# A change to a kernel

A Trainium2 kernel in raw Bass. Each change is traced through the code before it is run; then its result is given, and at the end why.

## The inputs

The reference program's inputs, by name, type and shape:

~~~text
x: float32 [3125, 256]
src: int32 [53125]
dst: int32 [53125]
L0_gnn_W1: float32 [256, 1024]
L0_gnn_b1: float32 [1024]
L0_gnn_g1: float32 [1024]
L0_gnn_beta1: float32 [1024]
L0_gnn_W2: float32 [1024, 512]
L0_gnn_b2: float32 [512]
L0_gnn_g2: float32 [512]
L0_gnn_beta2: float32 [512]
L0_gnn_W3: float32 [512, 256]
L0_gnn_b3: float32 [256]
L0_gnn_g3: float32 [256]
L0_gnn_beta3: float32 [256]
L0_mix_w_qkv: float32 [768, 256, 5]
L0_mix_bn_gamma: float32 [768]
L0_mix_bn_beta: float32 [768]
L0_mix_w_dw: float32 [768, 1, 5]
L0_mix_w_pw: float32 [768, 32, 1]
L0_mix_w_res: float32 [256, 512, 1]
L0_mix_b_res: float32 [256]
L0_ffn_attention_mask: float32 [8, 1, 1, 128]
L0_ffn_wr: float32 [256, 1]
L0_ffn_br: float32 [1]
L0_ffn_w1: float32 [256, 1024]
L0_ffn_b1: float32 [1024]
L0_ffn_w2: float32 [1024, 256]
L0_ffn_b2: float32 [256]
~~~

## The kernel

This version passes the check below. Parts that the changes do not touch are left out, as marked.

~~~python
from contextlib import ExitStack
import numpy as np
import concourse.bass as bass
from concourse import mybir
F32 = mybir.dt.float32
F16 = mybir.dt.float16
BF16 = mybir.dt.bfloat16
I32 = mybir.dt.int32
ALU = mybir.AluOpType
ACT = mybir.ActivationFunctionType
AX = mybir.AxisListType.X
N = 3125
E = 53125
P = 125
T = N // P
G = 5
D = 256
D1, D2, D3 = 1024, 512, 256
CW = G * P + 1
CH = CW // 2
NC = T // G
EC = 512
ER = -(-E // EC)
EQ = 4
HALO = 40
EW = EC + 2 * HALO
NWIN = -(-E // HALO)
EB = 32
# ... lines 29 to 33 left out
SHIFTS = 10
ROUNDS_EQ = HALO // SHIFTS
EQW = EC + HALO
KSEL = N // 2 - 1
EPS = 1e-5
F16_TOP = 32000.0
X_SCALE = 2048.0
BALL = float(np.float32(1.0 - 1e-5))
RMAX = float(np.arctanh(np.float64(np.float32(1.0 - 1e-5))))
ROUND = 1.5 * 2 ** 23
NT = 6
# ... lines 45 to 48 left out
RING = 4
XHAT = 256.0
HEAD = 5
LOOPS = (T - HEAD) // RING
FANNED = P // 16 * 16
# ... lines 54 to 65 stand in the diff
AFTER = {name: n + 1 for names in (ACT_MILESTONES, DVE_MILESTONES) for n, name in enumerate(names)}
class Steps:
    def __init__(self, eng, sem):
        self.eng, self.sem, self.base, self.k = eng, sem, 0, 0
    def did(self, ins):
        ins.then_inc(self.sem, 1)
        self.k += 1
    def settle(self):
        self.eng.wait_ge(self.sem, self.base + self.k)
    def enter(self, i, per):
        self.outer, self.per = self.k, per
        self.base, self.k = i * per + self.outer, 0
    def leave(self, times):
        assert self.k == self.per, (self.k, self.per)
        self.base, self.k = 0, self.outer + times * self.per
def free(ap, offset, dims):
    return bass.AP(ap.tensor, ap.offset + offset, [list(ap.ap[0])] + [list(d) for d in dims])
# ... lines 83 to 85 left out
def _build(ctx, nc, a, out, scratch):
    counts_dram, w_dram = scratch["counts"], scratch["w"]
    def sb(name, shape, dt):
        return ctx.enter_context(nc.sbuf_tensor(name, shape, dt))
    sems = {}
    def sem(name):
        if name not in sems:
            sems[name] = ctx.enter_context(nc.semaphore(name))
        return sems[name]
    def milestone(name):
        return sem("act_milestones" if name in ACT_MILESTONES else "dve_milestones")
    psum = ctx.enter_context(nc.psum_tensor("psum", [128, 8, 512], F32))
    rows = sb("rows", [128, T * D], F32)
    acc = sb("acc", [128, T * D], F32)
    big = sb("big", [128, 12800], F32)
# ... lines 101 to 104 left out
    scr = sb("scr", [128, 15328], F32)
    ident = sb("ident", [128, 128], F32)
    ones = sb("ones", [128, 128], F32)
    ident16 = sb("ident16", [128, 128], F16)
# ... lines 109 to 111 left out
    def take(region, n):
        t = {"scr": scr, "col": col, "wm": wm, "big": big}[region]
        o = at[region]
        at[region] = o + n
        assert at[region] <= t.shape[1], (region, at[region])
        return t[:, o:o + n]
    x_rows = rows[:P, :].rearrange("p (t d) -> p t d", t=T)
    x2 = rows[:P, :].bitcast(F16).rearrange("p (t h d) -> p t h d", t=T, h=2)
    accv = acc[:P, :].rearrange("p (t d) -> p t d", t=T)
    zv = accv
# ... lines 122 to 141 left out
    wq = take("wm", 2 * 768).rearrange("p (k n) -> p k n", k=2)
    wp = take("wm", NT * 128).rearrange("p (m n) -> p m n", m=NT)
    wres = take("wm", 4 * D).rearrange("p (k n) -> p k n", k=4)
    b1r, b2r, b3r = wm[:P, 0:1024], wm[:P, 1024:1536], wm[:P, 1536:1792]
    g3r, be3r = wm[:P, 1792:2048], wm[:P, 2048:2304]
    fb2r, wrr = wm[:P, 2304:2560], wm[:P, 2560:2816]
# ... lines 148 to 150 left out
    xbuf = take("scr", G * D)[:P].rearrange("p (t d) -> p t d", t=G)
    gram = take("scr", 512).rearrange("p (k n) -> p k n", k=2)
# ... lines 153 to 155 left out
    gw = scr[:, 0:2 * 768].rearrange("p (k n) -> p k n", k=2)
# ... lines 157 to 161 left out
    esrc = take("scr", EW)[:ER]
    ekey = take("scr", EW)[:ER]
    edp = take("scr", EW)[:ER]
    edt = take("scr", EW)[:ER]
    wkey = take("scr", EW)[:ER]
    fwd = take("scr", EC)[:ER]
# ... lines 168 to 188 stand in the diff
    nT16[1] = take("scr", 2 * CW)
    nT16 = [x.bitcast(F16).rearrange("p (n c) -> p n c", n=4) for x in nT16]
    be2w = take("scr", 512)[:P]
    at["scr"] = 0
    pre = [take("scr", 1024)[:P] for _ in range(2)]
    xT = take("scr", 8 * P).rearrange("p (k q) -> p k q", k=8)
# ... lines 195 to 212 left out
    stats = c_(T * 6)[:P].rearrange("p (t s) -> p t s", t=T)
    mv = c_(T * 2)[:P].rearrange("p (t s) -> p t s", t=T)
    rstd, dinv, ca, cb, cc, cd = (c_(T)[:P] for _ in range(6))
    dx, d2in, d2out, d3in, d3out = (c_(T)[:P] for _ in range(5))
    st2 = c_(12)[:P].rearrange("p (a s) -> p a s", a=2)
    st3, st4, mv3, mv4 = c_(6)[:P], c_(6)[:P], c_(2)[:P], c_(2)[:P]
    rs3, rs4, root3, root4 = (c_(1)[:P] for _ in range(4))
    mv2, rs2, root2 = c_(2)[:P], c_(1)[:P], c_(1)[:P]
# ... lines 221 to 228 stand in the diff
    ss1 = c_(4)
    bound = c_(8)
    w1_scale, w1_back, gw2_scale, gw2_back = (c_(1) for _ in range(4))
    y_scale, y_back, h2_scale = (c_(T)[:P] for _ in range(3))
# ... lines 233 to 238 left out
    flagf, flagi = c_(1), c_(1).bitcast(I32)
    wv, brc = (c_(T)[:P] for _ in range(2))
# ... lines 241 to 243 left out
    group_of, least_tile = c_(1)[:ER], c_(1)[:ER]
    tiles25 = c_(T)
# ... lines 246 to 252 stand in the diff
        return psum[:p, b, o:o + n]
    def turned(b, n):
        return psum[:, b, :].bitcast(F16)[:, 0:n * (P + 1)].rearrange("p (n q) -> p n q", n=n)[:, :, 0:P]
    def pair(i, p=128):
        return psum[:p, 2 * i:2 * i + 2, 0:CH]
# ... lines 258 to 269 left out
    def _(sp):
        def load(dst, src, name):
            sp.dma_start(dst, src).then_inc(sem(name), 16)
# ... lines 273 to 289 left out
        sp.wait_ge(sem("blocks_cleared"), 1)
        for b in range(4):
            load(wp[32 * b:32 * b + 32, :, 32 * b:32 * b + 32], a["wpw"][b], "mixw_loaded")
        for dst, name in ((g1c, "g1"), (be1c, "be1"), (fb1c, "fb1"), (g2c, "g2"), (be2c, "be2")):
# ... lines 294 to 296 left out
        sp.wait_ge(milestone("flag_ready"), AFTER["flag_ready"])
        far = sp.value_load(flagi[0:1, 0:1], min_val=0, max_val=1)
        with sp.If(far > 0):
            with sp.Fori(1, NWIN) as w:
                for side in (0, 1):
                    sp.wait_ge(sem("window_used"), w * 2 + (side - 1))
                    for dst, name in ((esrc_i, "src_pad"), (edst_i, "dst_pad")):
                        o = PADE - HALO + (w * HALO if side == 0 else w * (-HALO))
                        sp.dma_start(dst, bass.AP(a[name].tensor, o, [[EC, ER], [1, EW]])).then_inc(
# ... lines 306 to 313 stand in the diff
            sp.wait_ge(sem("landed"), groups)
        def fetch(t, s):
            load_rows(ring[s], counts_dram[t].rearrange("p (t q) -> p t q", t=T), f"ring_loaded{s}")
        def fetch_x(t, s):
            sp.dma_start(xslot[s], xd[:, bass.ds(t, 1), :].rearrange("p o d -> p (o d)")).then_inc(
                sem(f"xslot{s}_loaded"), 16)
        for layer in range(3):
            base = layer * T
            for t in range(HEAD):
                if base + t >= RING:
                    sp.wait_ge(sem("agg_done"), base + t - RING + 1)
                if layer == 0:
# ... lines 326 to 337 stand in the diff
                    sp.wait_ge(sem("fx_done"), 1)
                    fetch_x(t, 0)
            if layer == 1:
                sp.wait_ge(sem("h2_done"), T)
                load(f1, a["f1"].rearrange("(k p) n -> p k n", p=128), "ffnw_loaded")
                load(f2, a["f2"].rearrange("(k p) n -> p k n", p=128), "ffnw_loaded")
            with sp.Fori(0, LOOPS) as i:
                for k in range(HEAD, HEAD + RING):
                    sp.wait_ge(sem("agg_done"), i * RING + (base + k - RING + 1))
# ... lines 347 to 349 left out
                    if layer == 0:
                        sp.wait_ge(sem("fx_done"), i * RING + (k - RING + 1))
                        fetch_x(i * RING + k, k % RING)
        sp.wait_ge(milestone("router_done"), AFTER["router_done"])
        sp.wait_ge(sem("agg_done"), 3 * T)
        sp.dma_start(w_dram.rearrange("(p t) -> p t", t=T), wv).then_inc(sem("w_stored"), 16)
        sp.wait_ge(sem("w_stored"), 16)
        load_rows(wall, bass.AP(w_dram.tensor, 0, [[0, P], [1, N]]), "wall_loaded")
        od = out.rearrange("(t p) d -> p t d", p=P)
        with sp.Fori(0, NC) as i:
            sp.wait_ge(sem("final_done"), i * G + G)
            for lo, hi in PARTS_OF_ROWS:
                sp.dma_start(od[lo:hi, bass.ds(i * G, G), :], accv[lo:hi, bass.ds(i * G, G), :]).then_inc(
                    sem("stored"), 16)
        sp.wait_ge(sem("stored"), ROWS_IN * NC)
    @block.gpsimd
    def _(pool):
        done = Steps(pool, sem("pool_steps"))
        pool.memset(wb[:P, 0:3072], 0.0).then_inc(sem("zi_ready"), 1)
        pool.memset(eps, EPS).then_inc(sem("eps_ready"), 1)
        done.did(pool.memset(pool_pause, 0.0))
        pool.memset(eps_x, EPS / XHAT ** 2).then_inc(sem("eps_ready"), 1)
        pool.memset(wp[:, :, :], 0.0).then_inc(sem("blocks_cleared"), 1)
        done.did(pool.memset(ident[:, :], 0.0))
        done.did(pool.memset(ones[:, :], 1.0))
        done.did(pool.memset(kones[:, :], 0.0))
        done.settle()
        pool.affine_select(out=ident[:, :], in_=ident[:, :], compare_op=ALU.not_equal, fill=1.0, base=0,
                           pattern=[[-1, 128]], channel_multiplier=1).then_inc(sem("ident_ready"), 1)
        pool.wait_ge(sem("ident_ready"), 1)
# ... lines 380 to 386 stand in the diff
        pool.iota(group_of, pattern=[[0, 1]], base=0, channel_multiplier=1,
                  allow_small_or_imprecise_dtypes=True).then_inc(sem("iota_ready"), 1)
        pool.wait_ge(sem("ident_ready"), 2)
        pool.memset(free(zT, P * G, [[NC * CW, 2], [CW, NC], [1, 1]]), 0.0).then_inc(sem("ident_ready"), 1)
        pool.wait_ge(sem("ident_ready"), 3)
        pool.wait_ge(sem("zi_ready"), 1)
        pool.tensor_copy(zi[:, (T - 1) * P:T * P], ident[:P, 0:P]).then_inc(sem("zi_ready"), 1)
        pool.wait_ge(sem("counts_cleared"), ROWS_IN * T)
        pool.wait_ge(milestone("edges_ready"), AFTER["edges_ready"])
        pool.wait_ge(milestone("value_kept"), AFTER["value_kept"])
# ... lines 397 to 412 left out
        pool.wait_ge(sem("k_done"), 4 * NC)
        pool.memset(tri[:, :], 0.0).then_inc(sem("tri"), 1)
        pool.wait_ge(sem("tri"), 1)
        pool.affine_select(out=tri[:, :], in_=tri[:, :], compare_op=ALU.is_ge, fill=1.0, base=0,
                           pattern=[[-1, 128]], channel_multiplier=1).then_inc(sem("tri"), 1)
        pool.wait_ge(sem("rows1_ready"), T)
        pool.memset(free(nT16[1], P * G, [[CW, 4], [1, 1]]), 0.0).then_inc(sem("npad_done"), 1)
# ... lines 420 to 426 stand in the diff
        pool.wait_ge(milestone("fscale_done"), AFTER["fscale_done"])
        pieces = [(wa[:, c * 512:(c + 1) * 512], f1s[:, c], 0) for c in range(4)]
        pieces += [(wb[:, c * 512:(c + 1) * 512], f2s[:, c], 1) for c in range(4)]
        for c, (raw, kept, which) in enumerate(pieces):
# ... lines 431 to 435 left out
            pool.tensor_tensor(kept[:, 1, :], temp, kept[:, 0, :], ALU.subtract).then_inc(sem("fpiece_done"), 1)
            pool.wait_ge(sem("fpiece_done"), c + 1)
        def stage_rows(c):
# ... lines 439 to 445 left out
            pool.tensor_tensor(stage16[c % 2][:, 1], stage, stage16[c % 2][:, 0], ALU.subtract).then_inc(
# ... lines 447 to 466 left out
        done.did(dve.scalar_tensor_tensor(out=key, in0=esrc, scalar=float(N), in1=edp,
                                          op0=ALU.mult, op1=ALU.add))
        done.settle()
        done.did(dve.scalar_tensor_tensor(out=key, in0=est, scalar=float(P * (N - 1)), in1=key,
                                          op0=ALU.mult, op1=ALU.add))
        done.did(dve.scalar_tensor_tensor(out=edp, in0=edt, scalar=-float(P), in1=edp, op0=ALU.mult, op1=ALU.add))
# ... lines 473 to 483 left out
    def _(dve):
        done = Steps(dve, sem("dve_steps"))
        def layernorm_stats(src, width, n, t):
# ... lines 487 to 491 left out
            dve.bn_aggr(mv2, st2[:, 0:parts, :]).then_inc(sem(f"var{n}_done"), 1)
# ... lines 493 to 504 left out
        done.did(dve.scalar_tensor_tensor(out=bwd, in0=mid, scalar=float(N), in1=bwd, op0=ALU.is_lt, op1=ALU.mult))
        done.settle()
        done.did(dve.tensor_tensor(fwd, fwd, bwd, ALU.max))
        done.settle()
        dve.tensor_reduce(flagf[:ER], fwd, AX, ALU.max).then_inc(milestone("flag_part"), 1)
        dve.wait_ge(sem("flag_sum"), 1)
# ... lines 511 to 516 stand in the diff
                dve.wait_ge(sem("alike_used"), r - 1)
            dve.tensor_tensor(alike[r % 2], free(ekey, 0, [[0, SHIFTS], [1, EQW]]),
# ... lines 519 to 531 stand in the diff
                for side in (0, 1):
                    fs = sem("far_steps")
                    per = KEY_STEPS + 3 * (EC // EB)
                    inner = Steps(dve, fs)
                    inner.base = w * (2 * per) + (side - 2) * per
# ... lines 537 to 547 left out
        done.did(dve.scalar_tensor_tensor(out=bwd, in0=bwd, scalar=2.0e7, in1=free(ekey, HALO, [[1, EC]]),
                                          op0=ALU.mult, op1=ALU.add))
        done.settle()
        dve.tensor_scalar(bwd, bwd, 2.0e7, None, ALU.min).then_inc(milestone("index_ready"), 1)
        dve.scalar_tensor_tensor(out=fwd, in0=fwd, scalar=1.0, in1=self_, op0=ALU.add, op1=ALU.add).then_inc(
# ... lines 553 to 556 left out
        dve.tensor_copy(eidx[:, :].rearrange("p (r g) -> p r g", g=EQ), at_r).then_inc(milestone("edges_ready"), 1)
# ... lines 558 to 560 left out
        done.did(dve.tensor_scalar(group_of, group_of, ROUND, ROUND, ALU.add, ALU.subtract))
        done.settle()
        done.did(dve.tensor_scalar(group_of, group_of, 1.0, None, ALU.add))
        done.settle()
        dve.tensor_scalar(reach, tiles25[:ER], least_tile, group_of, ALU.is_ge, ALU.mult).then_inc(
# ... lines 566 to 655 stand in the diff
        last.then_inc(milestone("wp_done"), 1)
        dve.wait_ge(sem("bnsum_done"), 1)
        dve.tensor_scalar(tmp6, bank(3, 128, NT), 1.0 / N, None, ALU.mult).then_inc(milestone("bnvar_done"), 1)
        done.did(dve.tensor_scalar(bnt, bank(3, 128, NT, 16), 1.0 / N, None, ALU.mult))
        done.settle()
        dve.wait_ge(milestone("bnroot_done"), AFTER["bnroot_done"])
        done.did(dve.reciprocal(tmp6, tmp6))
        done.settle()
        done.did(dve.tensor_tensor(bns, tmp6, bng, ALU.mult))
        done.settle()
# ... lines 666 to 672 stand in the diff
        for L, width in ((0, D1), (1, D2)):
            o = 3 * L
# ... lines 675 to 689 left out
        for back, scale, src in ((w1_back, w1_scale, w1_back), (gw2_back, gw2_scale, bound[:, 1:2])):
# ... lines 691 to 719 left out
        for c in range(NC):
            hT = hTs[c % 2]
            for m in range(NT):
                dve.wait_ge(sem("s_done"), c * NT + (m + 1))
# ... lines 724 to 746 left out
                dve.tensor_tensor(q, q, tdiv, ALU.mult).then_inc(sem("o_done"), 1)
                dve.wait_ge(sem("o_done"), c * 4 + (n + 1))
# ... lines 749 to 755 stand in the diff
            done.settle()
            for j in range(G):
                t = c * G + j
                dve.tensor_tensor(x2[:, t, 1, :], xbuf[:, j, :], x2[:, t, 0, :], ALU.subtract).then_inc(
# ... lines 760 to 773 left out
        done.did(dve.tensor_scalar(f4, f4, BALL, None, ALU.min))
# ... lines 775 to 781 stand in the diff
            dve.tensor_scalar(hbuf[:, 0:width], bank(7, P, width), scale[:, bass.ds(t, 1)], None,
                              ALU.mult).then_inc(sem(f"hbuf{layer}_done"), 1)
            dve.wait_ge(sem(f"hi{layer}_done"), t + 1)
            dve.tensor_tensor(tile[:, t, 1, :], hbuf[:, 0:width], tile[:, t, 0, :], ALU.subtract).then_inc(
                sem(f"lo{layer}_done"), 1)
        def sum_rows(t, b):
# ... lines 788 to 791 left out
            dve.tensor_tensor(y16[:, 1, :], ysum, y16[:, 0, :], ALU.subtract).then_inc(sem("ylo_done"), 1)
# ... lines 793 to 796 left out
        def rows2_sum(t):
            dve.wait_ge(sem("h2_done"), t + 1)
            dve.wait_ge(sem("lo2_done"), t)
            dve.tensor_tensor(hbuf, bank(7, P, D2), be2w, ALU.add).then_inc(sem("hbuf2_done"), 1)
# ... lines 801 to 843 left out
        def step2(t, b, first=False, last=False):
# ... lines 845 to 875 left out
        def step3(t, b, first=False):
# ... lines 877 to 907 left out
        done.did(dve.reciprocal(g_scale, g_back))
        done.did(dve.tensor_tensor(out_back, g_back, f_back[:, 1:2], ALU.mult))
        dve.reciprocal(f_scale, f_back).then_inc(milestone("fscale_done"), 1)
        STEP3 = 10
        dve.wait_ge(sem("be3_added"), T)
        dve.wait_ge(sem("lo3_done"), T)
        for t in range(HEAD):
            step3(t, t % 2, first=t == 0)
        with dve.Fori(0, LOOPS) as i:
# ... lines 917 to 922 left out
        dve.tensor_scalar(wv, wv, brc[:, 0:1], None, ALU.add).then_inc(milestone("router_done"), 1)
        dve.wait_ge(milestone("router_done"), AFTER["router_done"])
        dve.tensor_scalar(pref, wv, -1.0, None, ALU.mult).then_inc(milestone("negw_done"), 1)
        def count_above(t):
            dve.wait_ge(sem("wall_loaded"), ROWS_IN)
# ... lines 928 to 930 left out
        def take_y(t):
            dve.wait_ge(sem("ypart_done"), t // G * 8 + 8)
            dve.scalar_tensor_tensor(out=x_rows[:, t, :], in0=accumulator(t % G), scalar=out_back[:P],
                                     in1=fb2r, op0=ALU.mult, op1=ALU.add).then_inc(sem("yffn_evac"), 1)
# ... lines 935 to 1002 left out
        dve.wait_ge(sem("xn2_added"), NC)
# ... lines 1004 to 1011 left out
    def _(act):
# ... lines 1013 to 1020 stand in the diff
        act.wait_ge(milestone("ratio2_done"), AFTER["ratio2_done"])
        act.activation(cb, cb, ACT.Sqrt, scale=float(D)).then_inc(milestone("norm_done"), 1)
# ... lines 1023 to 1039 stand in the diff
        for c in range(4):
            done.settle()
            done.did(act.activation(junk, wa[:, c * 512:(c + 1) * 512], ACT.Square, accum_out=ss1[:, c:c + 1]))
        for L, (w, nk, width, g, be) in enumerate(((w2, 8, D2, g1c, be1c), (w3, 4, D3, g2c, be2c))):
            o = 8 * L
            for k in range(nk):
# ... lines 1046 to 1049 left out
                done.did(act.activation(junk[:, 0:width], w[:, k, :], ACT.Square, scale=g[:, k:k + 1],
                                        accum_out=ssg[:, o + k:o + k + 1]))
# ... lines 1052 to 1057 stand in the diff
        done.did(act.activation(w1_back, bank(6, 128, 1, 22), ACT.Sqrt))
        act.activation(bound[:, 0:6], bank(6, 128, 6, 16), ACT.Sqrt).then_inc(milestone("bounds_read"), 1)
        act.wait_ge(milestone("bn_done"), AFTER["bn_done"])
        act.preload_act_table(ACT.Sqrt)
        def square(src, c, k):
            if c * 12 + k >= 3:
                act.wait_ge(sem("nc_done"), c * 12 + k - 2)
            dst = sq[:, k % 3, :]
            act.activation(halves(dst) if k >= NT else dst, src, ACT.Square).then_inc(sem("sq_done"), 1)
        def hidden(c, m):
            hT = hTs[c % 2]
            act.wait_ge(sem("qkv_done"), c * NT + (m + 1))
            if m == 0 and c >= 2:
                act.wait_ge(sem("res_done"), (c - 1) * G)
            act.activation(halves(hT[:, m, :]), pair(m % 2), ACT.Relu, scale=bns[:, m:m + 1],
                           bias=bnt[:, m:m + 1]).then_inc(sem("h_done"), 1)
            act.wait_ge(sem("h_done"), c * NT + (m + 1))
# ... lines 1075 to 1108 left out
        def turn_in(t, k_tiles, g, be, layer):
            act.wait_ge(sem(f"trx{layer}_done"), t + 1)
            act.wait_ge(sem(f"h{layer}_done"), t)
            for k in range(k_tiles):
                last = act.activation(xT[:, k, :], bank(5 + k // 4, 128, P, (k % 4) * P), ACT.Identity,
                                      scale=g[:, k:k + 1], bias=be[:, k:k + 1])
# ... lines 1115 to 1152 left out
        def step1(t, b, before=2):
# ... lines 1154 to 1180 left out
        def step2(t, b, first=False, last=False):
# ... lines 1182 to 1194 left out
        step2(T, 1, last=True)
        def turned_rows(c, n):
            tiles = ROUNDS[n]
            act.wait_ge(sem("tr_done"), c * 3 + n + 1)
            dst = free(nT16[c % 2], tiles[0] * P, [[P, len(tiles)], [CW, 4], [1, P]])
# ... lines 1200 to 1234 left out
        for c in range(NC):
            for m in range(8):
# ... lines 1237 to 1240 left out
                act.activation(halves(gtemp[q % GR]), inner(m), ACT.Gelu_apprx_tanh, scale=hid_back,
                               bias=fb1c[:, m:m + 1]).then_inc(sem("gelu_done"), 1)
# ... lines 1243 to 1246 left out
                if m % 4 and c >= 1 and passes < 2 * ACT_COUNTS:
                    t = T - ACT_COUNTS + passes // 2
                    act.wait_ge(sem("wall_loaded"), ROWS_IN)
# ... lines 1250 to 1259 left out
    def _(pe):
        def mm(o, l, r, start, stop):
            return pe.matmul(o, l, r, start=start, stop=stop)
        pe.wait_ge(sem("ident_ready"), 3)
# ... lines 1264 to 1293 stand in the diff
                for j in range(4):
                    last = pe.transpose(bank(4 + k, 128, P, j * P), zv[:, G * c + j, k * 128:(k + 1) * 128],
                                        ident[:P, 0:P])
                last.then_inc(sem("trz_done"), 1)
            pe.wait_ge(sem("z_done"), G * c + 5)
            pe.wait_ge(sem("zT_done"), 3 * c)
# ... lines 1300 to 1336 stand in the diff
            for k in range(2):
                last = mm(bank(3, 128, 1, 16 + m), wq[:, k, m * 128:(m + 1) * 128], zcol[:, k:k + 1],
# ... lines 1339 to 1378 left out
            last.then_inc(sem("qkv_done"), 1)
# ... lines 1380 to 1398 left out
                last.then_inc(sem("s_done"), 1)
# ... lines 1400 to 1458 left out
        both = [lambda s: x2[:, s, :, :].rearrange("p h d -> p (h d)")]
        wide = [lambda s: h2in[:, s, 0, :], lambda s: h2in[:, s, 1, :]]
        def loads(layer, k, i):
            first = ROWS_IN * ((layer * T + k) // RING + 1)
# ... lines 1463 to 1512 left out
        def step1(t, k, i, before=2):
# ... lines 1514 to 1529 left out
        def step2(t, k, i, first=False):
# ... lines 1531 to 1660 left out
~~~

## The check

Each version is built for the chip and then run in the instruction-level simulator with its race detector on. The run must end, and the outputs must be finite and agree with the reference within bounds. A version can fail by a data race, a semaphore race, a deadlock, NaN or inf, wrong values, a read of memory that it has not written, or a refusal by the build. The simulator fills memory that was never written with NaN and refuses most reads of bytes that still belong to an earlier tile.

## Change 1, to the kernel above

~~~diff
--- before.py
+++ after.py
@@ -54,12 +54,13 @@
 PARTS_OF_ROWS = ((0, FANNED), (FANNED, P))
 ROWS_IN = 16 * len(PARTS_OF_ROWS)
 ACT_MILESTONES = (
-    "ident16_ready", "value_kept", "xroot_done", "norm_done", "log_done", "zrow_done", "droot_done", "bnroot_done",
+    "ident16_ready", "xroot_done", "norm_done", "log_done", "value_kept", "zrow_done", "droot_done", "bnroot_done",
     "bounds_read", "n4root_done", "tanh_done", "fnorm_done",
 )
 DVE_MILESTONES = (
-    "flag_part", "flag_ready", "index_ready", "value_ready", "edges_ready", "reach_ready", "needed_ready",
-    "xvar_done", "ratio2_done", "ratio_done", "needs_ready", "degree_read", "dinv_read", "nzrow_done", "gram_copied", "wp_done", "bnvar_done", "bn_done", "be2w_read",
+    "flag_part", "flag_ready", "xvar_done", "ratio2_done", "ratio_done", "zscale_ready",
+    "index_ready", "value_ready", "edges_ready", "reach_ready", "needed_ready", "needs_ready",
+    "nzrow_done", "gram_copied", "dinv_read", "wp_done", "bnvar_done", "bn_done", "be2w_read",
     "n4_ready", "f4_ready", "fscale_done", "router_done", "negw_done", "least_done", "last_done",
     "bound_found",
 )
@@ -168,21 +169,22 @@
     bwd = take("scr", EC)[:ER]
     edp16 = take("scr", EC // 2)[:ER].bitcast(BF16)
     edt16 = take("scr", EC // 2)[:ER].bitcast(BF16)
-    iop = take("scr", P * EB // 2)[:ER].bitcast(BF16).rearrange("p (q j) -> p q j", q=P)
+    iop = take("scr", P)[:ER].bitcast(BF16)
     hTs = [hT0, scr[:, at_edges:at_edges + NT * CW].rearrange("p (m c) -> p m c", m=NT)]
     late = take("big", EQ * ER // 2)
     evalue = late.bitcast(F16)
     eidx = sb("eidx", [128, EQ * ER], I32)
-    equal = acc[:ER, :].bitcast(BF16)
-    alike = [acc[:ER, s * SHIFTS * EQW // 2:(s + 1) * SHIFTS * EQW // 2].bitcast(F16).rearrange(
+    pairs_at = 2 * NC * CW
+    equal = big[:ER, pairs_at:pairs_at + EB * HALO].bitcast(BF16)
+    alike = [big[:ER, pairs_at + s * SHIFTS * EQW // 2:pairs_at + (s + 1) * SHIFTS * EQW // 2].bitcast(F16).rearrange(
         "p (s i) -> p s i", s=SHIFTS) for s in range(2)]
     OW = EB * (P + T)
     onehot = []
     for s in range(2):
-        o = 2 * NC * CW + s * OW // 2
+        o = pairs_at + s * OW // 2
         oh = big[:ER, o:o + OW // 2].bitcast(BF16)
-        onehot.append((oh[:, 0:EB * P].rearrange("p (q j) -> p q j", q=P),
-                       oh[:, EB * P:OW].rearrange("p (t j) -> p t j", t=T)))
+        onehot.append((oh[:, 0:EB * P].rearrange("p (j q e) -> p j q e", j=EB // 2, e=2),
+                       oh[:, EB * P:OW].rearrange("p (j t e) -> p j t e", j=EB // 2, e=2)))
     at["scr"] = at_edges
     ring = take("scr", RING * 1563)[:P].bitcast(F16)
     ring = [ring[:, s * 3126:s * 3126 + N].rearrange("p (t q) -> p t q", t=T) for s in range(RING)]
@@ -221,8 +223,8 @@
     eps = c_(1)
     bng, bnb, bns, bnt, wdw, tmp6 = (c_(NT) for _ in range(6))
     zcol = c_(2)
-    zrow = big[0:1, 11100:11100 + 256]
-    nzrow = big[0:1, 11100 + 256:11100 + 512]
+    zrow = big[0:1, 11900:11900 + 256]
+    nzrow = big[0:1, 11900 + 256:11900 + 512]
     g1c, be1c, fb1c, g2c, be2c = c_(8), c_(8), c_(8), c_(4), c_(4)
     ssw, ssg = c_(12), c_(12)
     ssb = c_(12)
@@ -246,7 +248,7 @@
     needed = c_(1)[:T]
     needs = c_(T).bitcast(I32)
     reach = d2in[:ER]
-    degree_rows = scr[:T, NT * CW + 2 * CW:NT * CW + 2 * CW + P]
+    xpoly, z_scale, z_shift = wv, y_scale, y_back
     wpieces = [(wa[:, c * 512:(c + 1) * 512], w1s[:, c]) for c in range(4)]
     wpieces += [(wb[:, c * 512:(c + 1) * 512], w2s[:, c]) for c in range(8)]
     def bank(b, p, n, o=0):
@@ -306,8 +308,8 @@
                             sem("window_loaded"), 16)
         sp.wait_ge(sem("counts_cleared"), ROWS_IN * T)
         load(w2, a["w2"].rearrange("(k p) n -> p k n", p=128), "layerw_loaded")
+        sp.wait_ge(milestone("needs_ready"), AFTER["needs_ready"])
         sp.wait_ge(sem("res_done"), T - G)
-        sp.wait_ge(milestone("needs_ready"), AFTER["needs_ready"])
         xd = a["x"].rearrange("(t p) d -> p t d", p=P)
         def landed(t):
             groups = sp.value_load(needs[0:1, bass.ds(t, 1)], min_val=1, max_val=GROUPS)
@@ -326,12 +328,16 @@
                     landed(t)
                 fetch(t, (base + t) % RING)
                 if layer == 0 and t == RING - 1:
+                    sp.wait_ge(sem("qkv_done"), NC * NT)
+                    sp.wait_ge(sem("s_done"), NC * NT)
+                    for dst, name, n in ((b1r, "b1", D1), (b2r, "b2", D2), (b3r, "b3", D3), (g3r, "g3", D3),
+                                         (be3r, "be3", D3)):
+                        load(dst, bass.AP(a[name].tensor, 0, [[0, P], [1, n]]), "rowa_loaded")
                     sp.wait_ge(sem("ft_done"), T)
                     sp.wait_ge(sem("res_done"), T)
                     for s in range(RING):
                         fetch_x(s, s)
-                    for dst, name, n in ((b1r, "b1", D1), (b2r, "b2", D2), (b3r, "b3", D3), (g3r, "g3", D3),
-                                         (be3r, "be3", D3), (fb2r, "fb2", D), (wrr, "wr", D)):
+                    for dst, name, n in ((fb2r, "fb2", D), (wrr, "wr", D)):
                         load(dst, bass.AP(a[name].tensor, 0, [[0, P], [1, n]]), "rowb_loaded")
                     load(brc[:, 0:1], bass.AP(a["br"].tensor, 0, [[0, P], [1, 1]]), "rowb_loaded")
                 if layer == 0 and t == RING:
@@ -380,7 +386,7 @@
         for b in range(4):
             done.did(pool.memset(kones[32 * b:32 * b + 32, 32 * b:32 * b + 32], 1.0))
             done.settle()
-        pool.iota(iop, pattern=[[1, P], [0, EB]], base=0, channel_multiplier=0,
+        pool.iota(iop, pattern=[[1, P], [0, 2]], base=0, channel_multiplier=0,
                   allow_small_or_imprecise_dtypes=True).then_inc(sem("ident_ready"), 1)
         pool.iota(tiles25, pattern=[[1, T]], base=0, channel_multiplier=0,
                   allow_small_or_imprecise_dtypes=True).then_inc(sem("iota_ready"), 1)
@@ -420,7 +426,7 @@
         pool.wait_ge(sem("lo2_done"), T)
         pool.wait_ge(sem("agg_done"), 2 * T)
         pool.memset(free(nT16[0], P * G, [[CW, 4], [1, 1]]), 0.0).then_inc(sem("npad_done"), 1)
-        pool.wait_ge(sem("rowb_loaded"), 16 * 8)
+        pool.wait_ge(sem("rowa_loaded"), 16 * 5)
         pool.wait_ge(sem("fx_done"), T)
         for t in range(T):
             pool.tensor_tensor(accv[:, t, :], accv[:, t, :], be3r, ALU.add).then_inc(sem("be3_added"), 1)
@@ -511,6 +517,60 @@
         done.did(dve.tensor_scalar(flagf[0:1], bank(7, 1, 1), 1.0, None, ALU.min))
         done.settle()
         dve.tensor_copy(flagi[0:1, 0:1], flagf[0:1]).then_inc(milestone("flag_ready"), 1)
+        dve.wait_ge(milestone("flag_ready"), AFTER["flag_ready"])
+        far = dve.value_load(flagi[0:1, 0:1], min_val=0, max_val=1)
+        dve.wait_ge(sem("x_loaded"), ROWS_IN)
+        for t in range(T):
+            done.did(dve.bn_stats(stats[:, t, :], x_rows[:, t, :]))
+        done.settle()
+        for t in range(T):
+            done.did(dve.bn_aggr(mv[:, t, :], stats[:, t:t + 1, :]))
+        done.settle()
+        means = mv[:, :, 0:1].rearrange("p t o -> p (t o)")
+        var = mv[:, :, 1:2].rearrange("p t o -> p (t o)")
+        dve.tensor_scalar(ca, var, EPS, None, ALU.add).then_inc(milestone("xvar_done"), 1)
+        dve.wait_ge(milestone("xroot_done"), AFTER["xroot_done"])
+        done.did(dve.reciprocal(rstd, rstd))
+        dve.wait_ge(milestone("xvar_done"), AFTER["xvar_done"])
+        done.did(dve.reciprocal(cb, ca))
+        done.settle()
+        dve.tensor_tensor(cb, var, cb, ALU.mult).then_inc(milestone("ratio2_done"), 1)
+        dve.wait_ge(milestone("norm_done"), AFTER["norm_done"])
+        done.did(dve.tensor_scalar(ca, cb, BALL, None, ALU.min))
+        done.did(dve.tensor_scalar(cb, cb, 1e-15, None, ALU.max))
+        done.settle()
+        done.did(dve.tensor_scalar(cc, ca, 1.0, None, ALU.add))
+        done.did(dve.tensor_scalar(cd, ca, -1.0, 1.0, ALU.mult, ALU.add))
+        done.settle()
+        done.did(dve.reciprocal(cd, cd))
+        done.settle()
+        dve.tensor_tensor(cc, cc, cd, ALU.mult).then_inc(milestone("ratio_done"), 1)
+        done.did(dve.tensor_tensor(dx, ca, ca, ALU.mult))
+        done.settle()
+        done.did(dve.tensor_scalar(xpoly, dx, 1.0 / 9.0, 1.0 / 7.0, ALU.mult, ALU.add))
+        done.settle()
+        for c in (1.0 / 5.0, 1.0 / 3.0, 1.0):
+            done.did(dve.tensor_tensor(xpoly, xpoly, dx, ALU.mult))
+            done.settle()
+            done.did(dve.tensor_scalar(xpoly, xpoly, c, None, ALU.add))
+            done.settle()
+        dve.wait_ge(milestone("log_done"), AFTER["log_done"])
+        done.did(dve.tensor_scalar(cd, cd, 0.5, None, ALU.mult))
+        done.did(dve.reciprocal(cb, cb))
+        done.settle()
+        done.did(dve.tensor_tensor(cd, cd, cb, ALU.mult))
+        done.did(dve.tensor_scalar(cc, ca, 0.1, None, ALU.is_lt))
+        done.settle()
+        done.did(dve.tensor_tensor(xpoly, xpoly, cd, ALU.subtract))
+        done.settle()
+        done.did(dve.tensor_tensor(xpoly, xpoly, cc, ALU.mult))
+        done.settle()
+        done.did(dve.tensor_tensor(cd, xpoly, cd, ALU.add))
+        done.settle()
+        done.did(dve.tensor_tensor(z_scale, rstd, cd, ALU.mult))
+        done.settle()
+        dve.scalar_tensor_tensor(out=z_shift, in0=means, scalar=-1.0, in1=z_scale, op0=ALU.mult,
+                                 op1=ALU.mult).then_inc(milestone("zscale_ready"), 1)
         done.settle()
         for r in range(ROUNDS_EQ):
             if r >= 2:
@@ -519,13 +579,11 @@
                               free(ekey, 1 + r * SHIFTS, [[1, SHIFTS], [1, EQW]]), ALU.is_equal).then_inc(
                 sem("alike_ready"), 1)
         dve.wait_ge(sem("alike_used"), ROUNDS_EQ)
-        done.did(dve.tensor_copy(bwd, bank(1, ER, EC)))
-        done.did(dve.tensor_copy(fwd, bank(0, ER, EC)))
+        done.did(dve.tensor_copy(bwd, bank(3, ER, EC)))
+        done.did(dve.tensor_copy(fwd, bank(2, ER, EC)))
         self_ = free(esrc, HALO, [[1, EC]])
         done.did(dve.tensor_tensor(self_, free(dstf, HALO, [[1, EC]]), self_, ALU.is_equal))
         done.settle()
-        dve.wait_ge(milestone("flag_ready"), AFTER["flag_ready"])
-        far = dve.value_load(flagi[0:1, 0:1], min_val=0, max_val=1)
         with dve.If(far > 0):
             dve.memset(sqjunk[:, 0:1], 0.0).then_inc(sem("window_used"), 1)
             with dve.Fori(1, NWIN) as w:
@@ -566,90 +624,34 @@
             milestone("reach_ready"), 1)
         done.did(dve.tensor_copy(edp16, free(edp, HALO, [[1, EC]])))
         done.did(dve.tensor_copy(edt16, free(edt, HALO, [[1, EC]])))
-        dve.wait_ge(sem("x_loaded"), ROWS_IN)
-        for t in range(T):
-            done.did(dve.bn_stats(stats[:, t, :], x_rows[:, t, :]))
-        done.settle()
         dve.wait_ge(sem("reach_turned"), 1)
-        dve.tensor_reduce(needed, bank(0, T, ER), AX, ALU.max).then_inc(milestone("needed_ready"), 1)
-        for t in range(T):
-            done.did(dve.bn_aggr(mv[:, t, :], stats[:, t:t + 1, :]))
-        done.settle()
-        var = mv[:, :, 1:2].rearrange("p t o -> p (t o)")
-        dve.tensor_scalar(ca, var, EPS, None, ALU.add).then_inc(milestone("xvar_done"), 1)
-        dve.wait_ge(milestone("xroot_done"), AFTER["xroot_done"])
-        done.did(dve.reciprocal(rstd, rstd))
-        dve.wait_ge(milestone("xvar_done"), AFTER["xvar_done"])
-        done.did(dve.reciprocal(cb, ca))
-        done.settle()
-        dve.tensor_tensor(cb, var, cb, ALU.mult).then_inc(milestone("ratio2_done"), 1)
-        for t in range(T):
-            done.did(dve.tensor_scalar(x_rows[:, t, :], x_rows[:, t, :], mv[:, t, 0:1], rstd[:, t:t + 1],
-                                       ALU.subtract, ALU.mult))
-        dve.wait_ge(milestone("norm_done"), AFTER["norm_done"])
-        done.did(dve.tensor_scalar(ca, cb, BALL, None, ALU.min))
-        done.did(dve.tensor_scalar(cb, cb, 1e-15, None, ALU.max))
-        done.settle()
-        done.did(dve.tensor_scalar(cc, ca, 1.0, None, ALU.add))
-        done.did(dve.tensor_scalar(cd, ca, -1.0, 1.0, ALU.mult, ALU.add))
-        done.settle()
-        done.did(dve.reciprocal(cd, cd))
-        done.settle()
-        dve.tensor_tensor(cc, cc, cd, ALU.mult).then_inc(milestone("ratio_done"), 1)
-        done.did(dve.tensor_tensor(dx, ca, ca, ALU.mult))
-        done.settle()
-        done.did(dve.tensor_scalar(rstd, dx, 1.0 / 9.0, 1.0 / 7.0, ALU.mult, ALU.add))
-        done.settle()
-        for c in (1.0 / 5.0, 1.0 / 3.0, 1.0):
-            done.did(dve.tensor_tensor(rstd, rstd, dx, ALU.mult))
-            done.settle()
-            done.did(dve.tensor_scalar(rstd, rstd, c, None, ALU.add))
-            done.settle()
-        dve.wait_ge(milestone("log_done"), AFTER["log_done"])
-        done.did(dve.tensor_scalar(cd, cd, 0.5, None, ALU.mult))
-        done.did(dve.reciprocal(cb, cb))
-        done.settle()
-        done.did(dve.tensor_tensor(cd, cd, cb, ALU.mult))
-        done.did(dve.tensor_scalar(cc, ca, 0.1, None, ALU.is_lt))
-        done.settle()
-        done.did(dve.tensor_tensor(rstd, rstd, cd, ALU.subtract))
-        done.settle()
-        done.did(dve.tensor_tensor(rstd, rstd, cc, ALU.mult))
-        done.settle()
-        done.did(dve.tensor_tensor(cd, rstd, cd, ALU.add))
-        done.settle()
-        for t in range(T):
-            dve.tensor_scalar(zv[:, t, :], x_rows[:, t, :], cd[:, t:t + 1], None, ALU.mult).then_inc(
-                sem("z_done"), 1)
+        dve.tensor_reduce(needed, bank(6, T, ER, 256), AX, ALU.max).then_inc(milestone("needed_ready"), 1)
         dve.wait_ge(sem("needed_turned"), 1)
-        dve.tensor_scalar(needs[0:1, :], bank(0, 1, T, 128), 1.0, None, ALU.max).then_inc(milestone("needs_ready"), 1)
+        dve.tensor_scalar(needs[0:1, :], bank(6, 1, T, 384), 1.0, None, ALU.max).then_inc(milestone("needs_ready"), 1)
         dve.wait_ge(sem("ident_ready"), 2)
         done.settle()
         for b in range(EC // EB):
             ohp, oht = onehot[b % 2]
             if b >= 2:
                 dve.wait_ge(sem("degree_used"), b - 1)
-            done.did(dve.tensor_tensor(ohp, free(edp16, b * EB, [[0, P], [1, EB]]), iop, ALU.is_equal))
-            dve.tensor_tensor(oht, free(edt16, b * EB, [[0, T], [1, EB]]), iop[:, 0:T, :],
-                              ALU.is_equal).then_inc(sem("onehot_done"), 1)
-        dve.wait_ge(sem("degree_used"), EC // EB)
-        dve.tensor_copy(degree_rows, bank(7, T, P)).then_inc(milestone("degree_read"), 1)
-        dve.wait_ge(sem("degree_turned"), 1)
-        dve.tensor_scalar(dinv, bank(7, P, T, 128), 1.0, None, ALU.add).then_inc(milestone("dinv_read"), 1)
-        dve.wait_ge(milestone("droot_done"), AFTER["droot_done"])
-        done.did(dve.reciprocal(dinv, dinv))
-        done.settle()
+            done.did(dve.tensor_tensor(ohp, free(edp16, b * EB, [[2, EB // 2], [0, P], [1, 2]]),
+                                       free(iop, 0, [[0, EB // 2], [2, P], [1, 2]]), ALU.is_equal))
+            dve.tensor_tensor(oht, free(edt16, b * EB, [[2, EB // 2], [0, T], [1, 2]]),
+                              free(iop, 0, [[0, EB // 2], [2, T], [1, 2]]), ALU.is_equal).then_inc(
+                sem("onehot_done"), 1)
         dve.wait_ge(milestone("zrow_done"), AFTER["zrow_done"])
         dve.tensor_scalar(nzrow, zrow, -1.0 / N, None, ALU.mult).then_inc(milestone("nzrow_done"), 1)
         dve.wait_ge(sem("gram_done"), 1)
-        done.did(dve.tensor_copy(zcol, bank(2, 128, 2)))
-        dve.tensor_copy(gram, psum[:, 0:2, 0:D]).then_inc(milestone("gram_copied"), 1)
+        done.did(dve.tensor_copy(zcol, bank(1, 128, 2, 416)))
+        dve.tensor_copy(gram, psum[:, 0, :].rearrange("p (k n) -> p k n", k=2)).then_inc(milestone("gram_copied"), 1)
+        dve.wait_ge(sem("degree_used"), EC // EB)
+        dve.tensor_scalar(dinv, bank(7, P, T), 1.0, None, ALU.add).then_inc(milestone("dinv_read"), 1)
         done.settle()
         dve.wait_ge(sem("mixw_loaded"), 16 * 10)
         dve.wait_ge(sem("gw_done"), 1)
         for k in range(2):
             done.did(dve.tensor_tensor(gw[:, k, 0:512], bank(4 + 2 * k, 128, 512), wq[:, k, 0:512], ALU.mult))
-            last = dve.tensor_tensor(gw[:, k, 512:768], bank(5 + 2 * k, 128, 256), wq[:, k, 512:768], ALU.mult)
+            last = dve.tensor_tensor(gw[:, k, 512:768], bank(5, 128, 256, 256 * k), wq[:, k, 512:768], ALU.mult)
             last.then_inc(sem("wgw_done"), 1)
         for m in range(NT):
             last = dve.tensor_scalar(wp[:, m, :], wp[:, m, :], wdw[:, m:m + 1], None, ALU.mult)
@@ -666,7 +668,10 @@
         done.did(dve.tensor_tensor(bnt, bnt, bns, ALU.mult))
         done.settle()
         dve.tensor_tensor(bnt, bnb, bnt, ALU.subtract).then_inc(milestone("bn_done"), 1)
-        done.did(dve.tensor_scalar(dx, dinv, X_SCALE, None, ALU.mult))
+        dve.wait_ge(milestone("droot_done"), AFTER["droot_done"])
+        done.did(dve.reciprocal(dinv, dinv))
+        done.settle()
+        done.did(dve.scalar_tensor_tensor(out=dx, in0=dinv, scalar=X_SCALE, in1=rstd, op0=ALU.mult, op1=ALU.mult))
         done.did(dve.tensor_scalar(ca, dinv, 1.0 / X_SCALE, None, ALU.mult))
         done.settle()
         dve.wait_ge(milestone("bounds_read"), AFTER["bounds_read"])
@@ -749,7 +754,8 @@
             dve.wait_ge(sem("rows1_ready"), c * G)
             for j in range(G):
                 t = c * G + j
-                done.did(dve.tensor_scalar(xbuf[:, j, :], x_rows[:, t, :], dx[:, t:t + 1], None, ALU.mult))
+                done.did(dve.tensor_scalar(xbuf[:, j, :], x_rows[:, t, :], mv[:, t, 0:1], dx[:, t:t + 1],
+                                           ALU.subtract, ALU.mult))
             done.settle()
             for j in range(G):
                 done.did(dve.tensor_copy(x2[:, c * G + j, 0, :], xbuf[:, j, :]))
@@ -775,7 +781,7 @@
         done.did(dve.reciprocal(n4, n4))
         done.settle()
         dve.tensor_tensor(f4, f4, n4, ALU.mult).then_inc(milestone("f4_ready"), 1)
-        dve.wait_ge(sem("rowb_loaded"), 16 * 8)
+        dve.wait_ge(sem("rowa_loaded"), 16 * 5)
         def rows_out(t, width, tile, scale, layer):
             dve.wait_ge(sem(f"h{layer}_done"), t + 1)
             dve.wait_ge(sem(f"lo{layer}_done"), t)
@@ -1013,8 +1019,6 @@
         done = Steps(act, sem("act_steps"))
         act.wait_ge(sem("ident_ready"), 1)
         act.copy(ident16[:, :], ident[:, :]).then_inc(milestone("ident16_ready"), 1)
-        act.wait_ge(sem("value_turned"), 1)
-        act.copy(evalue, bank(3, 128, EQ * ER)).then_inc(milestone("value_kept"), 1)
         act.wait_ge(sem("eps_ready"), 2)
         act.wait_ge(milestone("xvar_done"), AFTER["xvar_done"])
         act.activation(rstd, ca, ACT.Sqrt).then_inc(milestone("xroot_done"), 1)
@@ -1023,17 +1027,28 @@
         act.wait_ge(milestone("ratio_done"), AFTER["ratio_done"])
         act.activation(cd, cc, ACT.Ln).then_inc(milestone("log_done"), 1)
         act.wait_ge(sem("ident_ready"), 3)
-        for c in range(NC):
+        act.wait_ge(milestone("zscale_ready"), AFTER["zscale_ready"])
+        def z_rows(c):
+            for t in range(c * G, c * G + G):
+                act.activation(zv[:, t, :], x_rows[:, t, :], ACT.Identity, scale=z_scale[:, t:t + 1],
+                               bias=z_shift[:, t:t + 1]).then_inc(sem("z_done"), 1)
+        def turned_z(c):
             for k in range(2):
                 act.wait_ge(sem("trz_done"), 3 * c + k + 1)
                 act.copy(zT[:, k, c * CW:c * CW + 4 * P], bank(4 + k, 128, 4 * P)).then_inc(sem("zT_done"), 1)
             act.wait_ge(sem("trz_done"), 3 * c + 3)
             act.copy(zT[:, :, c * CW + 4 * P:c * CW + 5 * P],
                      bank(6, 128, 2 * P).rearrange("p (k q) -> p k q", k=2)).then_inc(sem("zT_done"), 1)
-        act.wait_ge(sem("zsum_done"), 1)
-        act.copy(zrow, bank(3, 1, D)).then_inc(milestone("zrow_done"), 1)
-        act.wait_ge(milestone("dinv_read"), AFTER["dinv_read"])
-        act.activation(dinv, dinv, ACT.Sqrt).then_inc(milestone("droot_done"), 1)
+        z_rows(0)
+        z_rows(1)
+        turned_z(0)
+        for c in range(2, NC):
+            z_rows(c)
+        turned_z(1)
+        act.wait_ge(sem("value_turned"), 1)
+        act.copy(evalue, bank(3, 128, EQ * ER)).then_inc(milestone("value_kept"), 1)
+        for c in range(2, NC):
+            turned_z(c)
         act.wait_ge(sem("layerw_loaded"), 48)
         act.wait_ge(sem("cols_loaded"), 80)
         junk = sqw
@@ -1052,6 +1067,10 @@
             done.settle()
             last = act.activation(ssb[:, o:o + nk], be, ACT.Square)
             last.then_inc(sem("squares_done"), 1)
+        act.wait_ge(sem("zsum_done"), 1)
+        act.copy(zrow, bank(3, 1, D)).then_inc(milestone("zrow_done"), 1)
+        act.wait_ge(milestone("dinv_read"), AFTER["dinv_read"])
+        act.activation(dinv, dinv, ACT.Sqrt).then_inc(milestone("droot_done"), 1)
         act.wait_ge(milestone("bnvar_done"), AFTER["bnvar_done"])
         act.activation(tmp6, tmp6, ACT.Sqrt, bias=eps).then_inc(milestone("bnroot_done"), 1)
         act.wait_ge(sem("bounds_done"), 1)
@@ -1264,30 +1283,33 @@
         pe.wait_ge(milestone("flag_part"), AFTER["flag_part"])
         mm(bank(7, 1, 1), ones[:ER, 0:1], flagf[:ER], True, True).then_inc(sem("flag_sum"), 1)
         pe.wait_ge(milestone("ident16_ready"), AFTER["ident16_ready"])
-        for r in range(ROUNDS_EQ):
+        def count_alike(r):
             pe.wait_ge(sem("alike_ready"), r + 1)
             for k in range(SHIFTS):
                 first, final = r + k == 0, r * SHIFTS + k == HALO - 1
                 behind = HALO - 1 - r * SHIFTS - k
-                mm(bank(0, ER, EC), ident16[:ER, 0:ER], alike[r % 2][:, k, HALO:HALO + EC], first, final)
-                last = mm(bank(1, ER, EC), ident16[:ER, 0:ER], alike[r % 2][:, k, behind:behind + EC], first, final)
+                mm(bank(2, ER, EC), ident16[:ER, 0:ER], alike[r % 2][:, k, HALO:HALO + EC], first, final)
+                last = mm(bank(3, ER, EC), ident16[:ER, 0:ER], alike[r % 2][:, k, behind:behind + EC], first, final)
             last.then_inc(sem("alike_used"), 1)
-        for name, b, tile in (("index", 2, bwd), ("value", 3, fwd)):
+        def turn_edges(name, b, tile):
             pe.wait_ge(milestone(f"{name}_ready"), AFTER[f"{name}_ready"])
             for g in range(EQ):
                 last = pe.transpose(bank(b, 128, ER, g * ER), tile[:, g * 128:(g + 1) * 128], ident[:ER, 0:ER])
             last.then_inc(sem(f"{name}_turned"), 1)
-        pe.wait_ge(milestone("reach_ready"), AFTER["reach_ready"])
-        pe.transpose(bank(0, T, ER), reach, ident[:ER, 0:ER]).then_inc(sem("reach_turned"), 1)
-        pe.wait_ge(milestone("needed_ready"), AFTER["needed_ready"])
-        pe.transpose(bank(0, 1, T, 128), needed, ident[:T, 0:T]).then_inc(sem("needed_turned"), 1)
+        def turn_reach():
+            pe.wait_ge(milestone("reach_ready"), AFTER["reach_ready"])
+            pe.transpose(bank(6, T, ER, 256), reach, ident[:ER, 0:ER]).then_inc(sem("reach_turned"), 1)
+        def turn_needed():
+            pe.wait_ge(milestone("needed_ready"), AFTER["needed_ready"])
+            pe.transpose(bank(6, 1, T, 384), needed, ident[:T, 0:T]).then_inc(sem("needed_turned"), 1)
         def degree(b):
             ohp, oht = onehot[b % 2]
             pe.wait_ge(sem("onehot_done"), b + 1)
             for j in range(EB):
-                last = mm(bank(7, T, P), oht[:, :, j], ohp[:, :, j], b + j == 0, b == EC // EB - 1 and j == EB - 1)
+                last = mm(bank(7, P, T), ohp[:, j // 2, :, j % 2], oht[:, j // 2, :, j % 2], b + j == 0,
+                          b == EC // EB - 1 and j == EB - 1)
             last.then_inc(sem("degree_used"), 1)
-        for c in range(NC):
+        def turn_z(c):
             for k in range(2):
                 pe.wait_ge(sem("z_done"), G * c + 4)
                 pe.wait_ge(sem("zT_done"), 3 * c - 3 + k + 1 if c else 0)
@@ -1300,37 +1322,58 @@
             for k in range(2):
                 last = pe.transpose(bank(6, 128, P, k * P), zv[:, G * c + 4, k * 128:(k + 1) * 128], ident[:P, 0:P])
             last.then_inc(sem("trz_done"), 1)
-        pe.wait_ge(milestone("needs_ready"), AFTER["needs_ready"])
-        pe.wait_ge(milestone("value_kept"), AFTER["value_kept"])
-        left = list(range(EC // EB))
-        for t in range(T):
-            if t % 3 and left:
-                degree(left.pop(0))
-            for m in range(2):
-                mm(bank(m, 128, D), zv[:, t, m * 128:(m + 1) * 128], zv[:, t, :], t == 0, False)
-            last = mm(bank(3, 1, D), ones[:P, 0:1], zv[:, t, :], t == 0, t == T - 1)
-        assert not left
+        def gram_rows(lo, hi):
+            for t in range(lo, hi):
+                pe.wait_ge(sem("z_done"), t + 1)
+                for m in range(2):
+                    mm(bank(0, 128, D, m * D), zv[:, t, m * 128:(m + 1) * 128], zv[:, t, :], t + m == 0, False)
+                last = mm(bank(1, 1, D), ones[:P, 0:1], zv[:, t, :], t == 0, t == T - 1)
+            return last
+        turn_z(0)
+        gram_rows(0, 2)
+        count_alike(0)
+        count_alike(1)
+        gram_rows(2, 4)
+        count_alike(2)
+        gram_rows(4, 5)
+        count_alike(3)
+        turn_z(1)
+        gram_rows(5, 10)
+        turn_edges("index", 2, bwd)
+        turn_edges("value", 3, fwd)
+        turn_z(2)
+        gram_rows(10, 11)
+        turn_reach()
+        gram_rows(11, 12)
+        turn_needed()
+        for b in range(T - 12):
+            last = gram_rows(12 + b, 13 + b)
+            if b < T - 13:
+                degree(b)
+            if b == 3 or b == 7:
+                turn_z(3 if b == 3 else 4)
         last.then_inc(sem("zsum_done"), 1)
-        pe.wait_ge(milestone("degree_read"), AFTER["degree_read"])
-        pe.transpose(bank(7, P, T, 128), degree_rows, ident[:T, 0:T]).then_inc(sem("degree_turned"), 1)
+        degree(T - 13)
+        degree(T - 12)
         pe.wait_ge(milestone("nzrow_done"), AFTER["nzrow_done"])
         for m in range(2):
-            mm(bank(m, 128, D), nzrow[:, m * 128:(m + 1) * 128], zrow, False, True)
+            mm(bank(0, 128, D, m * D), nzrow[:, m * 128:(m + 1) * 128], zrow, False, True)
         for k in range(2):
-            last = mm(bank(2, 128, 1, k), zrow[:, k * 128:(k + 1) * 128], ones[0:1, 0:1], True, True)
+            last = mm(bank(1, 128, 1, 416 + k), zrow[:, k * 128:(k + 1) * 128], ones[0:1, 0:1], True, True)
         last.then_inc(sem("gram_done"), 1)
+        for b in range(T - 11, EC // EB):
+            degree(b)
         pe.wait_ge(milestone("gram_copied"), AFTER["gram_copied"])
         pe.wait_ge(sem("mixw_loaded"), 16 * 10)
         pe.wait_ge(sem("zT_done"), 3 * NC)
-        pe.wait_ge(milestone("dinv_read"), AFTER["dinv_read"])
         for m in range(2):
-            for n0, n1, b in ((0, 512, 4 + 2 * m), (512, 768, 5 + 2 * m)):
+            for n0, n1, b, o in ((0, 512, 4 + 2 * m, 0), (512, 768, 5, m * 256)):
                 for k in range(2):
-                    last = mm(bank(b, 128, n1 - n0), gram[:, k, m * 128:(m + 1) * 128], wq[:, k, n0:n1],
+                    last = mm(bank(b, 128, n1 - n0, o), gram[:, k, m * 128:(m + 1) * 128], wq[:, k, n0:n1],
                               k == 0, k == 1)
         last.then_inc(sem("gw_done"), 1)
         pe.wait_ge(sem("wgw_done"), 2)
-        pe.wait_ge(milestone("zrow_done"), AFTER["zrow_done"])
+        pe.wait_ge(milestone("value_kept"), AFTER["value_kept"])
         for m in range(NT):
             for k in range(2):
                 mm(bank(3, 128, 1, m), gw[:, k, m * 128:(m + 1) * 128], ones[:, 0:1], k == 0, k == 1)
~~~

### Trace

1. Hunks in order.
- Milestones: ACT and DVE tuples reordered; `degree_read` dropped, `zscale_ready` added.
- Buffers: `iop` shrinks to `take("scr", P)`; `equal` and `alike` move from `acc` to `big` at 6260; one-hot layout becomes (j, q, e).
- `zrow`/`nzrow` move from 11100 to 11900.
- `degree_rows` goes; `xpoly`, `z_scale`, `z_shift` alias `wv`, `y_scale`, `y_back`.
- SP: `needs_ready` wait moves; row loads split into five on `rowa_loaded` and three on `rowb_loaded`.
- Pool: iota pattern `[[1, P], [0, 2]]`; wait becomes `rowa_loaded`, 16 * 5.
- DVE: x statistics move ahead of edge matching; counts read from banks 2 and 3; reach/needed in bank 6; degree in bank 7; gram in bank 0; `dx` includes `rstd`; the printed `rowb_loaded` wait becomes `rowa_loaded`.
- ACT: makes z rows; `evalue`, `zrow` and `dinv` copies move.
- PE: z transposes, gram, matching and degree work interleave; z sums go to bank 1.

2. Milestone counts. ACT issues ident16, xroot, norm, log, value_kept, zrow, droot, bnroot, bounds_read, in tuple order. DVE issues flag_part, flag_ready, xvar, ratio2, ratio, zscale, index, value, edges, reach, needed, needs, nzrow, gram_copied, dinv, wp, also in tuple order. Each count has the right value.

3. Sizes in `big`. `CW` = 626, so `pairs_at` = 6260. One `alike` slot is 10 * 552 / 2 = 2760 columns, so both end at 11780. One-hot slots take 2 * 2400 and end at 11060. `zrow` and `nzrow` cover 11900 to 12412, clear of both. The place of `late` depends on a left-out `at["big"]` value.

4. Does moving z early destroy `alike`? z goes to `acc`, while `alike` and `equal` no longer live there. `onehot` reuses the `alike` bytes only after `dve.wait_ge(sem("alike_used"), ROUNDS_EQ)`, which closes that question.

5. Algebra. z = x * z_scale - mean * z_scale with z_scale = `rstd` * cd. The later `xbuf` uses (x - mean) * dx, with dx = dinv * X_SCALE * rstd, which replaces the earlier in-place normalisation. `rstd` is preserved because the polynomial now uses `xpoly`.

6. Degree schedule. T = 25 and EC // EB = 16. In `range(T - 12)` the trips b = 0..11 call degree(0..11); then come degree(12), degree(13), and after gram_done degree(14), degree(15). DVE block 15 needs `degree_used` 14, which degree(13) supplies before PE waits on `nzrow_done`. No cycle appears.

7. z handshakes. turn_z(0) needs z_done 5. ACT issues z_rows(0), z_rows(1), then turned_z(0). turn_z(1) needs zT_done 1..3, given by turned_z(0). turn_z(2) needs 4..6, given by turned_z(1). The value transposes come before turn_z(2), so ACT's `value_turned` wait is met. turn_z(3) at b == 3 needs turned_z(2), which is reachable; turn_z(4) follows likewise.

8. Accumulation groups. Gram halves share bank 0: start only at t + m == 0, so m = 1 overwrites with cleared bits and then accumulates. Bank 5 holds two gw groups in sequence; the second start clears bits after the first has finished, leaving its data. The starts in both are sound by the Trainium skill's PSUM page.

9. Bank 6. turn_z(2) writes columns 0..249 there and ACT reads them after trz_done 9. PE then runs gram_rows(10, 11) and `turn_reach()`, which writes bank 6 from column 256 after waiting only for `reach_ready`, a DVE count. Does anything make it wait for ACT's third copy? No printed line waits for zT_done 9 there; turn_z(3) does so only later. The PSUM page says such sharing of a bank and quadrant collides even at disjoint columns. DVE's `needed` reduction can meet the same ACT read. This conflict is possible.

10. z sum. PE writes `mm(bank(1, 1, D), ones[:P, 0:1], zv[:, t, :], ...)`, but ACT runs `act.copy(zrow, bank(3, 1, D))`. Bank 3 row 0 then holds the transposed edge values from `turn_edges("value", 3, fwd)`. That memory is written and its writer is ordered through `value_turned`, so there is no NaN and no race. `zrow`, `nzrow`, `zcol` and the batch-norm mean take edge counts in place of column sums. The values are finite and wrong; how far the outputs move depends on the bounds.

11. Split row loads. Old total on `rowb_loaded` was 7 + 1 = 8 loads, and Pool and DVE waited for 16 * 8. New: `rowa_loaded` gets 5, `rowb_loaded` gets 2 + 1 = 3, final value 48. Both printed waits became `rowa_loaded`, 16 * 5. Printed readers of the other three remain on DVE: `in1=fb2r` in `take_y` and `brc[:, 0:1]` before `router_done`. What orders them after their DMAs?

12. No printed line waits for `rowb_loaded` any more, and no hunk adds one. An unchanged wait for 128 in a left-out line would never be met by 48. Later `fetch` and `fetch_x` loads on SP have their own semaphores, but the DMA page says two DMAs of one queue are not ordered in completion. The printed lines leave the three `rowb_loaded` loads without a wait of their own.

13. rowa destinations. `b1r` to `be3r` overlay `wq` and `wp`, columns 0 to 2303. Their last matmul readers are covered by `qkv_done` and `s_done` at NC * NT. `fb2r` and `wrr` overlay `wres` and still wait for `res_done` T. These overlays close.

14. Ranking. The loads on `rowb_loaded` have no printed wait of their own, and the bank 6 overlap is an earlier possible race. A race detector should stop on either before outputs are compared. The bank 1 / bank 3 mismatch would give wrong values if neither is reported, and is the chief rival. The forecast is a data race.

Verdict before the run: it fails with a data race (chance of passing: 5 in 100).

### Result

The version failed with a data race.

~~~text
PsumBankConflict: PSUM bank conflict (core 0): PE WRITE(psum) and the earlier Activation READ(psum) both use PSUM bank 6, partitions 0-31, and nothing orders them: the earlier instruction is Activation instruction #39 and engine PE is only synchronized with Activation instructions through #35.
Prior Instruction I-4877 : ACT TensorCopy wait:S[trz_done]>=9 out=[dt.float32@big_set+1752:[[12800, 128], [3130, 2], [1, 125]]] in=[dt.float32@psum_set+3072:[[4096, 128], [1, 250]]]  update:S[zT_done]++1
Current Instruction I-6401 :  PE Matmult wait:S[dve_milestones]>=10 out=[dt.float32@psum_set+3328:[[4096, 25], [1, 104]]] in=[dt.float32@ident_set:[[128, 104], [1, 104]], dt.float32@col_set+375:[[888, 104], [1, 25]]] start_tensor_calc=True stop_tensor_calc=True is_transpose=True tile_size=(128, 32) tile_position=(0, 0)  update:S[reach_turned]++1
~~~

## Why change 1 failed

Another version passed the same check. Against the failing version (the hunks that bear on the fault; 3 others are left out):

~~~diff
--- before.py
+++ after.py
@@ -625,9 +625,9 @@
         done.did(dve.tensor_copy(edp16, free(edp, HALO, [[1, EC]])))
         done.did(dve.tensor_copy(edt16, free(edt, HALO, [[1, EC]])))
         dve.wait_ge(sem("reach_turned"), 1)
-        dve.tensor_reduce(needed, bank(6, T, ER, 256), AX, ALU.max).then_inc(milestone("needed_ready"), 1)
+        dve.tensor_reduce(needed, bank(2, T, ER), AX, ALU.max).then_inc(milestone("needed_ready"), 1)
         dve.wait_ge(sem("needed_turned"), 1)
-        dve.tensor_scalar(needs[0:1, :], bank(6, 1, T, 384), 1.0, None, ALU.max).then_inc(milestone("needs_ready"), 1)
+        dve.tensor_scalar(needs[0:1, :], bank(2, 1, T, 128), 1.0, None, ALU.max).then_inc(milestone("needs_ready"), 1)
         dve.wait_ge(sem("ident_ready"), 2)
         done.settle()
         for b in range(EC // EB):
@@ -1298,10 +1299,10 @@
             last.then_inc(sem(f"{name}_turned"), 1)
         def turn_reach():
             pe.wait_ge(milestone("reach_ready"), AFTER["reach_ready"])
-            pe.transpose(bank(6, T, ER, 256), reach, ident[:ER, 0:ER]).then_inc(sem("reach_turned"), 1)
+            pe.transpose(bank(2, T, ER), reach, ident[:ER, 0:ER]).then_inc(sem("reach_turned"), 1)
         def turn_needed():
             pe.wait_ge(milestone("needed_ready"), AFTER["needed_ready"])
-            pe.transpose(bank(6, 1, T, 384), needed, ident[:T, 0:T]).then_inc(sem("needed_turned"), 1)
+            pe.transpose(bank(2, 1, T, 128), needed, ident[:T, 0:T]).then_inc(sem("needed_turned"), 1)
         def degree(b):
             ohp, oht = onehot[b % 2]
             pe.wait_ge(sem("onehot_done"), b + 1)
~~~

The message names both accesses. ACT's last copy in `turned_z(2)` waits for `trz_done` 9 and reads `psum_set+3072`, bank 6, columns 0 to 249, on 128 partitions. PE's `turn_reach()` writes `psum_set+3328`, which is column 256 of the same bank, on 25 partitions. They share quadrant 0-31, although their columns are disjoint.

On PE the order is `turn_z(2)`, `gram_rows(10, 11)`, `turn_reach()`. The last waits only for `reach_ready`, value 10 of the DVE milestones. PE first requires `zT_done` 9 inside `turn_z(3)`, at the end of trip b == 3, so nothing printed orders ACT's read before this write. The kernel before the change put the same transpose in bank 0, which the printed ACT lines read only later, through `pair(0)` in `hidden`, and issued it ahead of every z transpose.

The repair moves `turn_reach`, `turn_needed` and both DVE reads to bank 2, removing the shared bank; this is a cure. The definition of `at_r`, through which DVE reads the index transposes that held bank 2 earlier, is left out.

The deciding rule, in the message and the Trainium skill's PSUM page, is that two engines must be ordered per bank and 32-partition quadrant, whatever the columns. By that page, a chip that overlaps the two raises `PSUM_COLLISION` and ACT can read wrong data. How often the timing would meet is not run.

The trace in hindsight. The forecast was right. Step 9 decided it: bank 6, columns 0..249 against column 256, `reach_ready` as the only wait, and `zT_done` 9 required only in `turn_z(3)`. The message confirms the pair and settles its doubt.

Step 14 set the `fb2r` and `brc` reads beside it; the run stopped before reaching them. The passing version adds a wait for `rowb_loaded` at 16 * 3. It also lacks the mismatch of step 10, since `zrow` is copied from bank 1. The failing run settles neither.

Steps 3, 12 and 13 rest partly on left-out lines: the start of `late`, any hidden `rowb_loaded` wait, and the readers behind `qkv_done` and `s_done`.

To carry over. When a change interleaves PE work and moves a small result into the spare columns of a PSUM bank, list every other engine that reads that bank in the shared quadrants and find the wait that puts each read before the new write; disjoint columns do not replace it.
